# A change to a kernel

A Trainium2 kernel in raw Bass. Each change is traced through the code before it is run; then its result is given, and at the end why.

## The inputs

From the reference program:

~~~python
kernel_name = 'mk_metaformer_d2_conv_nhwc1024_r4_0cff22'
~~~

The reference program's inputs, by name, type and shape:

~~~text
x: float32 [4, 24, 16, 256]
L0_conv_W_qkv: float32 [256, 768]
L0_conv_W_proj: float32 [256, 256]
L0_conv_b_proj: float32 [256]
L0_ffn_gate_w: float32 [256, 8]
L0_ffn_gate_b: float32 [8]
L0_ffn_w1: float32 [8, 256, 1024]
L0_ffn_b1: float32 [8, 1024]
L0_ffn_w2: float32 [8, 1024, 256]
L0_ffn_b2: float32 [8, 256]
L1_conv_W_qkv: float32 [256, 768]
L1_conv_W_proj: float32 [256, 256]
L1_conv_b_proj: float32 [256]
L1_ffn_router_w: float32 [256, 8]
L1_ffn_W1: float32 [8, 256, 1344]
L1_ffn_b1: float32 [8, 1344]
L1_ffn_W2: float32 [8, 672, 256]
L1_ffn_b2: float32 [8, 256]
~~~

## The kernel

This version passes the check below. Parts that the changes do not touch are left out, as marked.

~~~python
from contextlib import ExitStack
import concourse.bass as bass
from concourse import mybir
F32 = mybir.dt.float32
F32R = mybir.dt.float32r
BF16 = mybir.dt.bfloat16
I32 = mybir.dt.int32
ALU = mybir.AluOpType
ACT = mybir.ActivationFunctionType
AX = mybir.AxisListType
P = 128
B, N, PIX, C = 4, 24, 16, 256
BN = B * N
TOKENS = B * N * PIX
TILES = TOKENS // P
KC = C // P
HEADS, HD = 16, 16
HPH = P // HD
GROUP = 4
HGROUPS = HEADS // GROUP
NPT = P // PIX
E, TOPK = 8, 2
PAIRS = TILES * TOPK
ACT_TILES = 8
MAX_BLOCKS = (TOKENS * TOPK + E * (P - 1)) // P
MIN_BLOCKS = TOKENS * TOPK // P
TABLE = MAX_BLOCKS + 3
TAB = MAX_BLOCKS + MAX_BLOCKS % 2
# ... lines 29 to 35 stand in the diff
PIECES = 4
NEG = -1.0e30
BIG_ROW = 4096
class Ffn:
    def __init__(self, wide, kt, kh, chunk):
        self.wide, self.kt, self.kh, self.chunk, self.chunks = wide, kt, kh, chunk, wide // chunk
        self.bias_row = int(kh < P)
        self.seed_wide = wide + (0 if self.bias_row else C)
FFN = [Ffn(wide=1024, kt=8, kh=128, chunk=512), Ffn(wide=1344, kt=6, kh=112, chunk=336)]
WORDS = [KC * f.wide + f.kt * C for f in FFN]
SLOT_WORDS = max(WORDS)
SEED_WIDE = max(f.seed_wide for f in FFN)
LN_EPS = (1e-6, 1e-5)
class LayerSems:
    def __init__(self, sem, L):
# ... lines 51 to 56 left out
        self.var = sem(f"var_{L}")
        self.std = sem(f"std_{L}")
# ... lines 59 to 90 left out
        self.tab = sem(f"tab_{L}")
# ... lines 92 to 107 left out
        if FFN[L].bias_row:
            self.bias_hot = sem(f"bias_hot_{L}")
        else:
            self.gated = sem(f"gated_{L}")
        self.e_sb = sem(f"e_sb_{L}")
        self.added = sem(f"added_{L}")
        self.y_moved = sem(f"y_moved_{L}")
        self.raw_ready = sem(f"raw_ready_{L}")
        self.first_hi = sem(f"first_hi_{L}")
        self.pool_split = sem(f"pool_split_{L}")
        self.w_hi = sem(f"w_hi_{L}")
        self.w_lo = sem(f"w_lo_{L}")
        self.moe_done = sem(f"moe_done_{L}")
def metaformer(nc, x, conv_w, ffn_w, out):
    with ExitStack() as ctx:
        def sb(name, shape, dt=F32):
            return ctx.enter_context(nc.sbuf_tensor(name, shape, dt))
# ... lines 125 to 127 left out
        bank = [banks[:, i, :] for i in range(8)]
        w_hi = sb("w_hi", [P, SLOTS, SLOT_WORDS], F32R)
        w_lo = sb("w_lo", [P, SLOTS, SLOT_WORDS], F32R)
        raw = sb("raw", [P, 2, SLOT_WORDS])
        with nc.sbuf_tensor("seed_rows", [P, SLOTS * SEED_WIDE], F32) as seed_rows:
            pass
        xres = sb("xres", [P, TILES, C])
        region_d = sb("region_d", [P, max(HEADS * BN, SLOTS * SEED_WIDE - TILES * C)])
        with nc.sbuf_tensor("region_a", [P, 4096], F32) as region_a:
            pass
        with nc.sbuf_tensor("onehot_blk", [P, PAIRS, 5, TAB], BF16) as onehot_blk:
            pass
# ... lines 140 to 146 left out
        with nc.sbuf_tensor("region_b", [P, KC * TOKENS], F32) as region_b:
            pass
# ... lines 149 to 158 left out
        probs = region_a[0:BN, 0:HEADS * BN].rearrange("p (h m) -> p h m", h=HEADS)
        qmask = region_a[:, 1536:1536 + HEADS * BN].rearrange("p (h n) -> p h n", h=HEADS)
        o_sb = region_a[0:BN, :].rearrange("p (q c) -> p q c", q=PIX)
        xnT = region_b[:, :].rearrange("p (k t) -> p k t", k=KC)
        outT = region_b[:, :].rearrange("p (k n q) -> p k n q", k=KC, q=PIX)
        v_sb = raw[0:BN, 1, 0:PIX * (C + E)].rearrange("p (q c) -> p q c", q=PIX)
# ... lines 165 to 177 stand in the diff
        logits = sb("logits", [P, TILES, E])
        all_ones = sb("all_ones", [P, P])
        b_col = sb("b_col", [P, KC])
        b_route = sb("b_route", [P, KC, E])
        b_logit = sb("b_logit", [P, E])
        wprojT = sb("wprojT", [P, KC, C])
# ... lines 184 to 187 left out
        past_io = expert_io[:, 2 * C + FFN[1].chunk * 2:]
# ... lines 189 to 219 left out
        silu_g = expert_io[:, 2 * C:2 * C + FFN[1].chunk * 2]
        last_hots = [raw[:, 1, n * TILES * P:(n + 1) * TILES * P].rearrange("p (i t) -> p i t", i=TILES) for n in range(2)]
        last_y = [raw[:, 1, (2 * TILES + 2 * n) * P:][:, 0:C] for n in range(2)]
# ... lines 223 to 228 left out
        other_batch = sb("other_batch", [B, GROUP, BN], BF16)
# ... lines 230 to 245 left out
        lay = [LayerSems(sem, L) for L in range(2)]
# ... lines 247 to 255 left out
        stat = sem("stat")
# ... lines 257 to 261 left out
        part_in = [sem(f"part_in{i}") for i in range(PIECES)]
# ... lines 263 to 266 left out
        def wait_xn(eng, s, tiles):
            eng.wait_ge(s.xn, min(tiles, ACT_TILES))
            if tiles > ACT_TILES:
                eng.wait_ge(s.xn_dve, tiles - ACT_TILES)
# ... lines 271 to 276 left out
        def col(tab, b):
            return tab[:, bass.ds(b, 1)] if register(b) else tab[:, b:b + 1]
        def blk_value(eng, v, value):
            return eng.tensor_tensor(onehot_blk[:, :, v, :].rearrange("p (k i) b -> p k i b", k=TOPK),
                                     blk_hot[:, :, :].rearrange("p (k i) b -> p k i b", k=TOPK),
                                     value.unsqueeze(3).to_broadcast([P, TOPK, TILES, TAB]), ALU.mult)
        def block_count(eng):
            return eng.value_load(tab_blocks[0:1, 0:1], min_val=0, max_val=MAX_BLOCKS - MIN_BLOCKS) + MIN_BLOCKS
        def steps(eng, begin, end_less, blocks, step):
            with eng.Fori(begin, MIN_BLOCKS - end_less) as b:
                step(b)
            with eng.Fori(MIN_BLOCKS - end_less, MAX_BLOCKS - end_less) as b:
                with eng.If(b + end_less < blocks):
# ... lines 290 to 292 left out
        def block_loop(eng, step, lead, tab=None, gates=None):
            blocks = block_count(eng)
# ... lines 295 to 298 left out
            if tab is not None:
                eng.wait_ge(tab, 3)
            steps(eng, 2, lead, blocks, step)
            for n in range(lead, 0, -1):
                step(blocks - n, ahead=False, left=n)
            step(blocks, ahead=False, last=True)
        def piece_range(eng, b):
            if not after(b, 2):
                return None
            first = eng.value_load(col(tab_pieces, b - 2), min_val=0, max_val=PIECES * (E - SLOTS))
            end = eng.value_load(col(tab_pieces, b - 1), min_val=0, max_val=PIECES * (E - SLOTS))
            return first, end
        def for_pieces(eng, pieces, split):
            if pieces is None:
                return
            first, end = pieces
            def piece(i):
                with eng.If(first + i < end):
                    split(first + i)
                    if i + 1 < PIECES:
# ... lines 319 to 322 left out
        def expert_views(w, L, slot):
            f = FFN[L]
            w1 = w[:, slot, 0:KC * f.wide].rearrange("p (k n) -> p k n", k=KC)
            w2 = w[0:f.kh + f.bias_row, slot, KC * f.wide:KC * f.wide + f.kt * C].rearrange("p (k n) -> p k n", k=f.kt)
            return w1, w2
        def seed_row(L, slot):
            wide = FFN[L].seed_wide
            return seed_rows[:, 0:SLOTS * wide].rearrange("p (s n) -> p s n", s=SLOTS)[:, slot, :]
        @block.sync
        def _(sp):
            def load_x(L, src):
                v = src.rearrange("(i p) c -> p i c", p=P)
                s = lay[L]
                for done, a, b in ((s.x_in0, 0, 2), (s.x_in1, 2, 4), (s.x_in2, 4, 8), (s.x_in3, 8, 12)):
                    sp.dma_start(xres[:, a:b, :], v[:, a:b, :]).then_inc(done, 16)
            def load_conv(L):
                w_qkv, w_proj, b_proj = conv_w[L]
                sp.dma_start(wqkv[:, :, 0:3 * C], w_qkv.rearrange("(k p) n -> p k n", p=P)).then_inc(lay[L].conv_in, 16)
                sp.dma_start(wproj[:, :, 0:C], w_proj.rearrange("(k p) n -> p k n", p=P)).then_inc(lay[L].conv_in, 16)
                sp.dma_start(bproj[:, :], b_proj.partition_broadcast(P)).then_inc(lay[L].conv_in, 16)
            def load_route(L):
                router, router_b = ffn_w[L][0:2]
                sp.dma_start(wroute[:, :, :], router.rearrange("(k p) n -> p k n", p=P)).then_inc(lay[L].route_in, 16)
                sp.dma_start(b_col[:, :], conv_w[L][2].rearrange("(k p) -> p k", p=P), allow_slow_non_contiguous=True).then_inc(lay[L].route_in, 16)
                if router_b is not None:
                    sp.dma_start(broute[:, :], router_b.partition_broadcast(P)).then_inc(lay[L].route_in, 16)
            def load_seed(L, e):
                row, wide = seed_row(L, e % SLOTS), FFN[L].wide
                sp.dma_start(row[:, 0:wide], ffn_w[L][3][e].partition_broadcast(P)).then_inc(seed_dma, 16)
                seeds[0] += 1
                if not FFN[L].bias_row:
                    sp.dma_start(row[:, wide:wide + C], ffn_w[L][5][e].partition_broadcast(P)).then_inc(seed_dma, 16)
                    seeds[0] += 1
            def seed_loaded():
                sp.wait_ge(seed_dma, 16 * seeds[0])
                sp.sem_inc(seed_in, 1)
            def load_expert(L, e, half):
                f = FFN[L]
                w1, w2 = expert_views(raw, L, half)
# ... lines 362 to 364 left out
                parts = ((w1[:, 0, :], src1[:, 0, :], f.wide), (w1[:, 1, :], src1[:, 1, :], KC * f.wide),
                         (w2[0:f.kh, 0:kt2, :], src2[:, 0:kt2, :], KC * f.wide + kt2 * C),
                         (w2[0:f.kh, kt2:, :], src2[:, kt2:, :], WORDS[L]))
                for part, (to, src, end) in enumerate(parts):
                    pieces = -(-end // (WORDS[L] // PIECES))
                    if e >= SLOTS + 2:
                        sp.wait_ge(lay[L].w_lo, PIECES * (e - 2) + pieces)
                        if pieces == -(-f.wide // (WORDS[L] // PIECES)):
                            load_seed(L, e - 2)
                    elif 1 <= e <= SLOTS:
                        sp.wait_ge(lay[L].pool_split, PIECES * (e - 1) + pieces)
                    bias = f.bias_row and part == 2
                    if e < SLOTS:
                        sp.dma_start(to, src).then_inc(part_in[part], 16)
                        if bias:
                            sp.dma_start(w2[f.kh:, 0, :], ffn_w[L][5][e:e + 1, :]).then_inc(part_in[part], 16)
                    else:
                        sp.dma_start(to, src).then_inc(raw_dma[half], 16)
                        loads[half] += 1
                        if bias:
                            sp.dma_start(w2[f.kh:, 0, :], ffn_w[L][5][e:e + 1, :]).then_inc(raw_dma[half], 16)
                            loads[half] += 1
                    if e >= SLOTS + 2 and pieces == -(-f.wide // (WORDS[L] // PIECES)):
                        seed_loaded()
            def expert_loaded(L, half):
                sp.wait_ge(raw_dma[half], 16 * loads[half])
                sp.sem_inc(lay[L].raw_ready, 1)
# ... lines 392 to 396 left out
            for L in range(2):
                s = lay[L]
                for e in range(SLOTS):
                    if (L, e) != (1, 0):
                        load_expert(L, e, 0)
                load_expert(L, SLOTS, 0)
                dst = (mid_dram, out_rows)[L].rearrange("(i p) c -> p i c", p=P)
                xn_v = xn_dram.rearrange("(i p) c -> p i c", p=P)
                for g in range(3):
                    sp.wait_ge(s.xn2, 4 * (g + 1))
                    sp.dma_start(xn_v[:, 4 * g:4 * g + 4, :], xn2[:, 4 * g:4 * g + 4, :]).then_inc(s.store, 16)
                    sp.dma_start(dst[:, 4 * g:4 * g + 4, :], xres[:, 4 * g:4 * g + 4, :]).then_inc(s.store, 16)
                sp.wait_ge(s.store, 6 * 16)
                load_seed(L, 0)
                seed_loaded()
                for e in range(1, SLOTS):
                    load_seed(L, e)
                for e in range(1, SLOTS):
                    seed_loaded()
                expert_loaded(L, 0)
                sp.wait_ge(s.gathered, 16)
                load_expert(L, SLOTS + 1, 1)
                expert_loaded(L, 1)
                if L == 0:
                    load_conv(1)
                    sp.wait_ge(s.lg, 1)
                    load_route(1)
                for e in range(SLOTS + 2, E):
                    load_expert(L, e, (e - SLOTS) % 2)
                    expert_loaded(L, (e - SLOTS) % 2)
                for e in range(E - 2, E):
                    sp.wait_ge(s.w_lo, PIECES * e + 1)
                    load_seed(L, e)
                    seed_loaded()
# ... lines 431 to 437 stand in the diff
            sp.sem_inc(lay[1].moe_done, 1)
        @block.gpsimd
        def _(pool):
            cc = [0]
            def made(ins):
                cc[0] += 1
# ... lines 444 to 459 left out
            made(pool.affine_select(out=other_batch[:, :, :], in_=other_batch[:, :, :], compare_op=ALU.is_ge, fill=NEG,
                                    base=0, pattern=[[0, GROUP], [1, BN]], channel_multiplier=-N))
            made(pool.affine_select(out=other_batch[:, :, :], in_=other_batch[:, :, :], compare_op=ALU.is_ge, fill=NEG,
                                    base=N - 1, pattern=[[0, GROUP], [-1, BN]], channel_multiplier=N))
            pool.sem_inc(const_done, 1)
# ... lines 465 to 476 left out
            if SLOT_WORDS > WORDS[0]:
                made(pool.memset(raw[:, :, WORDS[0]:SLOT_WORDS], 0.0))
# ... lines 479 to 483 left out
            pool.sem_inc(const_done, 1)
            for L in range(2):
                s = lay[L]
                w = WORDS[L] // PIECES
                for q in range(PIECES * SLOTS):
                    e, at = q // PIECES, slice((q % PIECES) * w, (q % PIECES + 1) * w)
                    pool.wait_ge(s.first_hi, q + 1)
                    pool.tensor_tensor(w_lo[:, e, at], raw[:, 0, at], w_hi[:, e, at].bitcast(F32), ALU.subtract
                                       ).then_inc(s.pool_split, 1)
                pool.wait_ge(s.pool_split, PIECES * SLOTS)
# ... lines 494 to 499 left out
                pool.wait_ge(s.tab, 1)
                def gather(b):
                    if after(b, 2):
# ... lines 503 to 506 left out
                        pool.sem_inc(rows_go, 1)
# ... lines 508 to 511 left out
                def scatter(b):
                    if after(b, 1):
                        pool.wait_ge(s.added, 16 * b)
                    else:
                        pool.wait_ge(s.tab, 3)
# ... lines 517 to 521 left out
                    pool.sem_inc(rows_go, 1)
                    pool.indirect_dma_start(out=acc, out_offset=bass.IndirectOffsetOnAxis(ap=scol[:, :], axis=0),
                                            in_=y_out, in_offset=None, bounds_check=TOKENS - 1,
                                            oob_is_err=False, compute_op=ALU.add).then_inc(s.added, 16)
# ... lines 526 to 531 left out
                def last_scatter(b):
                    pool.wait_ge(s.gathered, 16 * b)
                    pool.tensor_copy(gcol[:, :], col(scatter_tab, b)).then_inc(s.scol, 1)
                    pool.wait_ge(s.scol, b + 1)
                    pool.wait_ge(s.e_sb, b + 1)
                    pool.wait_ge(s.added, 16 * b)
                    pool.sem_inc(rows_go, 1)
                    pool.indirect_dma_start(out=acc, out_offset=bass.IndirectOffsetOnAxis(ap=gcol[:, :], axis=0),
                                            in_=xg, in_offset=None, bounds_check=TOKENS - 1,
                                            oob_is_err=False, compute_op=ALU.add).then_inc(s.added, 16)
# ... lines 542 to 576 stand in the diff
                        nc.scalar.activation(xn[:, i, :], xres[:, i, :], ACT.Identity,
                                             bias=less_mean[:, i:i + 1], scale=rstd[:, i:i + 1]).then_inc(s.xn, 1)
                deviations(0, 0)
                normalise(0)
                deviations(1, 0)
                deviations(2, 0)
                normalise(1)
                for j in range(6):
                    act.wait_ge(s.xnT_mm, j + 1)
                    nc.scalar.copy(pair_of(xnT, j),
                                   bank[XT_BANKS[j]][:, :].rearrange("p (i k t) -> p i k t", i=2, k=KC)
                                   ).then_inc(s.xnT, 1)
                def values_out(j):
                    if L == 1 and j == 0:
                        act.wait_ge(lay[0].store, 96)
                    for q in (2 * j, 2 * j + 1):
                        act.wait_ge(s.v_mm, q + 1)
                        nc.scalar.copy(v_sb[:, q, :], bank[V_BANKS[q % 3]][0:BN, 0:C + E]).then_inc(s.v, 1)
                def exponentials(g):
                    act.wait_ge(s.sub, g + 1)
                    for h in range(GROUP * g, GROUP * (g + 1)):
                        o = (h - GROUP * g) * BN
                        exps = nc.scalar.activation(probs[:, h, :], bank[g][0:BN, o:o + BN], ACT.Exp,
                                                    bias=less_max[:, h:h + 1], accum_out=row_sum[:, h:h + 1])
                    exps.then_inc(s.expd, 1)
                def attn_out(g):
                    act.wait_ge(s.aT_mm, g + 1)
# ... lines 604 to 627 stand in the diff
                values_out(7)
# ... lines 629 to 635 stand in the diff
                        act.wait_ge(s.aT_mm, HGROUPS)
                    nc.scalar.copy(o_sb[:, :, 2 * HD * j:2 * HD * (j + 1)].rearrange("p q (h d) -> p h q d", h=2),
# ... lines 638 to 644 stand in the diff
                for j in range(0, 8, 2):
# ... lines 646 to 652 stand in the diff
                    if g == 2:
                        act.wait_ge(s.std, 6)
                        nc.scalar.activation(table_out[:, 2 * L + 1:2 * L + 2], std[:, 0:1], ACT.Exp)
                    act.wait_ge(s.rstd, 4 + g)
                    for i in range(4 * g, 4 * g + 4):
                        nc.scalar.activation(xn2[:, i, :], xres[:, i, :], ACT.Identity,
                                             bias=less_mean[:, i:i + 1], scale=rstd[:, i:i + 1]).then_inc(s.xn2, 1)
# ... lines 660 to 663 left out
                act.wait_ge(s.tab, 2)
                half = f.kt // 2
                def xT_high(b):
# ... lines 667 to 669 left out
                    nc.scalar.copy(xT_hi[:, :, :], bank[7][:, 0:C].rearrange("p (k s) -> p k s", k=KC)
# ... lines 671 to 673 left out
                def seed(b, e):
# ... lines 675 to 677 left out
                    nc.scalar.copy(banks[:, 0:f.chunks, 0:f.chunk],
                                   seed_row(L, e % SLOTS)[:, 0:f.wide].rearrange("p (c n) -> p c n", c=f.chunks)
                                   ).then_inc(s.seeded, 1)
                def split(q, b):
                    act.wait_ge(s.e_mm, b - 1)
                    act.wait_ge(s.raw_ready, q // PIECES + 1)
                    w = WORDS[L] // PIECES
                    at = bass.ds((q % PIECES) * w, w)
                    nc.scalar.copy(w_hi[:, (q // PIECES) % SLOTS, at], raw[:, (q // PIECES) % 2, at]
                                   ).then_inc(s.w_hi, 1)
                def step(b, ahead=True, last=False, left=0):
                    if after(b, 1):
                        for j in range(2):
                            act.wait_ge(s.hT_mm, 2 * b - 1 + j)
                            if f.bias_row and not register(b) and b == 1 and j == 0:
                                nc.scalar.copy(hT_hi[96:P, 0, :], bias_rows[96:P, 0, :]).then_inc(s.bias_hot, 1)
                                nc.scalar.copy(hT_lo[96:P, 0, :], bias_rows[96:P, 1, :]).then_inc(s.bias_hot, 1)
# ... lines 695 to 697 left out
                            nc.scalar.copy(hT_hi[0:f.kh, half * j:half * (j + 1), :],
                                           bank[4 + j][0:f.kh, 0:half * P].rearrange("p (k s) -> p k s", s=P)
                                           ).then_inc(s.hT_hi, 1)
                    if last:
# ... lines 702 to 720 left out
                        e_next = expert_of(b + 1)
                        pieces = piece_range(act, b)
                    xT_high(b + 1)
                    seed(b + 1, e_next)
                    for_pieces(act, pieces, lambda q: split(q, b))
                act.wait_ge(swept, 4 * (L + 1))
# ... lines 727 to 736 stand in the diff
                def chain(ins):
                    nchain[0] += 1
                    ins.then_inc(dve_chain, 1)
                    dve.wait_ge(dve_chain, nchain[0])
                def sums_of(tiles):
# ... lines 742 to 756 stand in the diff
                    chain(nc.vector.reciprocal(rstd[:, tiles], std[:, tiles]))
                    nc.vector.scalar_tensor_tensor(out=less_mean[:, tiles], in0=mean_var[:, tiles, 0], scalar=-1.0,
                                                   in1=rstd[:, tiles], op0=ALU.mult, op1=ALU.mult).then_inc(s.rstd, 1)
                def normalise(i, dst, done):
                    nc.vector.tensor_scalar(dst[:, i, :], xres[:, i, :], mean_var[:, i, 0:1], rstd[:, i:i + 1],
                                            ALU.subtract, ALU.mult).then_inc(done, 1)
                if L == 1:
                    dve.wait_ge(lay[0].std, 6)
                    dve.wait_ge(lay[0].xn2, TILES)
                    dve.wait_ge(lay[0].moe_done, 1)
                def x_here(j):
                    dve.wait_ge((s.x_in0, s.x_in1, s.x_in2, s.x_in2, s.x_in3, s.x_in3)[j], 16)
                    if L == 1:
                        tiles = slice(2 * j, 2 * j + 2)
                        dve.wait_ge(rows_mm, j + 1)
                        nc.vector.tensor_tensor(xres[:, tiles, :], xres[:, tiles, :],
                                                bank[XT_BANKS[j]][:, :].rearrange("p (i c) -> p i c", i=2), ALU.add
                                                ).then_inc(rows_added, 1)
                        dve.wait_ge(rows_added, j + 1)
                    sums_of(range(2 * j, 2 * j + 2))
                for g in range(3):
                    x_here(2 * g)
# ... lines 779 to 785 stand in the diff
                    normalise(i, xn, s.xn_dve)
                dve.wait_ge(fold_mm, FOLD_MM * L + 1)
                dve.wait_ge(s.route_in, 48 if L == 0 else 32)
                centred = wqkv[:, :, 3 * C:3 * C + E]
                nc.vector.scalar_tensor_tensor(out=centred, in0=bank[5][:, 0:E].unsqueeze(1).to_broadcast([P, KC, E]),
                                               scalar=-1.0 / C, in1=wroute[:, :, :], op0=ALU.mult, op1=ALU.add
                                               ).then_inc(fold, 1)
                dve.wait_ge(fold, FOLD * L + 1)
                for k in range(KC):
                    nc.vector.tensor_scalar(b_route[:, k, :], centred[:, k, :], b_col[:, k:k + 1], None, ALU.mult
# ... lines 796 to 798 left out
                for j in range(6):
                    dve.wait_ge(s.xnT, j + 1)
                    nc.vector.tensor_reduce(xm[:, 2 * j:2 * j + 2, :, :].rearrange("p i k n -> p (i k n)"),
                                            bank[XT_BANKS[j]][:, :].rearrange("p (n q) -> p n q", q=PIX), AX.X, ALU.add
# ... lines 803 to 806 left out
                for k in range(KC):
                    nc.vector.tensor_tensor(qmask[:, HPH * k:HPH * (k + 1), :],
                                            qk[:, 0, k, :].unsqueeze(1).to_broadcast([P, HPH, BN]),
                                            q_mask[:, :].unsqueeze(2).to_broadcast([P, HPH, BN]),
                                            ALU.mult).then_inc(s.qm, 1)
                def heads(g):
# ... lines 813 to 821 stand in the diff
                    chain(nc.vector.reciprocal(row_sum[:, heads(g)], row_sum[:, heads(g)]))
                    nc.vector.tensor_tensor(probs[:, heads(g), :], probs[:, heads(g), :],
                                            row_sum[:, heads(g)].unsqueeze(2).to_broadcast([BN, GROUP, BN]),
                                            ALU.mult).then_inc(s.attn, 1)
                dve.wait_ge(s.conv_in, 48)
                wait_xn(dve, s, TILES)
# ... lines 828 to 842 left out
                for g in range(3):
                    tiles = slice(4 * g, 4 * g + 4)
                    nc.vector.tensor_tensor(xres[:, tiles, :], xres[:, tiles, :],
                                            bproj[:, :].unsqueeze(1).to_broadcast([P, 4, C]), ALU.add).then_inc(s.b_added, 1)
# ... lines 847 to 858 left out
                dve.wait_ge(s.std, 3)
# ... lines 860 to 868 left out
                chain(nc.vector.tensor_tensor(x_logits[:, :, :], x_logits[:, :, :], tiles_bc(std[:, :]), ALU.mult))
                chain(nc.vector.tensor_tensor(x_logits[:, :, :], x_logits[:, :, :], experts_bc(b_logit[:, :]), ALU.add))
                def add_projected(j):
                    dve.wait_ge(s.y_mm, j + 1)
                    pair = slice(2 * (j % 4), 2 * (j % 4) + 2)
                    tiles = slice(2 * j, 2 * j + 2)
                    nc.vector.tensor_tensor(xres[:, tiles, :], xres[:, tiles, :], banks[:, pair, 0:C], ALU.add)
                    nc.vector.tensor_tensor(logits[:, tiles, :], x_logits[:, tiles, :], banks[:, pair, C:C + E], ALU.add
                                            ).then_inc(s.attn, 1)
                for j in range(6):
                    add_projected(j)
# ... lines 880 to 886 stand in the diff
                dve.wait_ge(s.rstd, 6)
                raw_logits = nc.vector.tensor_tensor(logits[:, :, :], logits[:, :, :], tiles_bc(rstd[:, :]), ALU.mult)
                if L == 0:
                    dve.wait_ge(const_done, 2)
                    chain(raw_logits)
                    raw_logits = nc.vector.tensor_tensor(logits[:, :, :], logits[:, :, :], experts_bc(broute[:, :]), ALU.add)
# ... lines 893 to 895 left out
                for k in range(TOPK):
                    chain(nc.vector.tensor_reduce(m_top[:, k, :], cur[:, :, :], AX.X, ALU.max))
                    chain(nc.vector.tensor_tensor(cand[:, :, :], cur[:, :, :], tiles_bc(m_top[:, k, :]), ALU.is_equal))
                    chain(nc.vector.tensor_tensor(cand[:, :, :], cand[:, :, :], experts_bc(expert_m8[:, :]), ALU.mult))
                    chain(nc.vector.tensor_reduce(i_top[:, k, :], cand[:, :, :], AX.X, ALU.min))
                    chain(nc.vector.tensor_tensor(pick[:, k, :, :].rearrange("p e i -> p i e"),
                                                  experts_bc(expert_m8[:, :]), tiles_bc(i_top[:, k, :]), ALU.is_equal))
                    if k == 0:
                        chain(nc.vector.scalar_tensor_tensor(out=lg2[:, :, :],
                                                             in0=pick[:, 0, :, :].rearrange("p e i -> p i e"),
                                                             scalar=NEG, in1=logits[:, :, :],
                                                             op0=ALU.mult, op1=ALU.add))
# ... lines 908 to 912 left out
                nc.vector.tensor_tensor(picked[:, :, :], pick[:, 0, :, :], pick[:, 1, :, :], ALU.add
# ... lines 914 to 918 left out
                chain(nc.vector.tensor_tensor_scan(incl[:, :, :].rearrange(flat), scan_keep[:, :, :].rearrange(flat),
                                                   total.rearrange(flat), 0.0, ALU.mult, ALU.add))
                chain(nc.vector.tensor_tensor(place[:, :, :], incl[:, :, :], from_here, ALU.add))
                chain(nc.vector.tensor_scalar(cnt_i[:, 0, :], incl[:, :, TILES - 1], float(P - 1), None, ALU.add))
                chain(nc.vector.tensor_scalar(cnt_i[:, 1, :], cnt_i[:, 0, :], 7, None, ALU.arith_shift_right))
                chain(nc.vector.tensor_scalar(nblk[:, :], cnt_i[:, 1, :], 1.0, None, ALU.max))
                chain(nc.vector.tensor_tensor_scan(endblk[:, :], scan_keep[:, 0, 1:1 + E], nblk[:, :], 0.0, ALU.mult, ALU.add))
                chain(nc.vector.tensor_tensor(base[:, :], endblk[:, :], nblk[:, :], ALU.subtract))
                chain(nc.vector.scalar_tensor_tensor(out=place[:, :, :], in0=base[:, :].unsqueeze(2)
                                                     .to_broadcast([P, E, TILES]), scalar=float(P),
                                                     in1=place[:, :, :], op0=ALU.mult, op1=ALU.add))
                chain(nc.vector.tensor_tensor(term[:, :, :, :], place[:, :, :].unsqueeze(1)
                                              .to_broadcast([P, TOPK, E, TILES]), pick[:, :, :, :], ALU.mult))
                chain(nc.vector.tensor_reduce(slot_f[:, :, :], term[:, :, :, :].rearrange("p k e i -> p k i e"),
                                              AX.X, ALU.add))
# ... lines 934 to 942 left out
                nc.vector.tensor_scalar(onehot_blk[:, :, 0, :], blk_hot[:, :, :], token_id[:, :], None, ALU.mult
# ... lines 944 to 946 left out
                for c in range(ROW_CHUNKS):
                    pairs = slice(c * step_rows, (c + 1) * step_rows)
# ... lines 949 to 954 left out
                chain(nc.vector.tensor_scalar(id_sb[:, 0, :], tokp[:, 0, :], -1.0, None, ALU.add))
                chain(nc.vector.tensor_tensor(id_sb[:, 0, :], id_sb[:, 0, :], tokp[:, 1, :], ALU.add))
                nc.vector.tensor_scalar(gather_tab[:, 0:TAB], id_sb[:, 0, :], 0.0, None, ALU.max).then_inc(s.tab, 1)
# ... lines 958 to 960 left out
                chain(nc.vector.tensor_reduce(blk_e[:, 0, :], blk_cmp[:, :, :], AX.X, ALU.add))
                chain(nc.vector.tensor_scalar(tab_e[:, :], blk_e[:, 0, :], float(E - 1), None, ALU.min))
                nc.vector.tensor_scalar(tab_blocks[:, :], endblk[0:1, E - 1:E], -float(MIN_BLOCKS), None, ALU.add
                                        ).then_inc(s.tab, 1)
                if L == 0:
                    dve.wait_ge(s.exp8, 2)
                    chain(nc.vector.tensor_reduce(small[:, 1, :], prob8[:, :, :], AX.X, ALU.add))
                else:
                    dve.wait_ge(s.exp8, 1)
                    chain(nc.vector.tensor_scalar(small[:, 1, :], small[:, 0, :], 1.0, None, ALU.add))
                chain(nc.vector.reciprocal(gate[:, 0, :], small[:, 1, :]))
                chain(nc.vector.tensor_tensor(gate[:, 1, :], small[:, 0, :], gate[:, 0, :], ALU.mult))
# ... lines 973 to 976 left out
                dve.wait_ge(s.pool_split, PIECES * SLOTS)
                dve.sem_inc(s.w_lo, PIECES * SLOTS)
# ... lines 979 to 983 left out
                def split(q):
                    dve.wait_ge(s.w_hi, q + 1)
                    w = WORDS[L] // PIECES
                    at = bass.ds((q % PIECES) * w, w)
                    slot = (q // PIECES) % SLOTS
                    nc.vector.tensor_tensor(w_lo[:, slot, at], raw[:, (q // PIECES) % 2, at],
                                            w_hi[:, slot, at].bitcast(F32), ALU.subtract).then_inc(s.w_lo, 1)
                def gate_bias(b):
# ... lines 992 to 995 left out
                    nc.vector.tensor_scalar(gated_bias[:, :], seed_row(L, e % SLOTS)[:, f.wide:f.wide + C],
                                            col(gate_tab, b), None, ALU.mult).then_inc(s.gated, 1)
                    dve.wait_ge(s.gated, b + 1)
# ... lines 999 to 1002 left out
                chain(nc.vector.tensor_scalar(free, tab_e[:, :], float(PIECES), float(PIECES * (E - SLOTS)), ALU.mult, ALU.min))
                chain(nc.vector.tensor_tensor_scan(done, ones[0:1, 0:TABLE], free, 0.0, ALU.add, ALU.min))
                chain(nc.vector.tensor_scalar(due, tab_e[:, 3:TABLE], float(PIECES), float(PIECES * (SLOTS - 1)),
                                              ALU.mult, ALU.subtract))
                chain(nc.vector.tensor_tensor(due, due, free[:, 0:TABLE - 3], ALU.min))
                chain(nc.vector.tensor_tensor(tab_pieces[:, 0:TABLE - 3], due, done[:, 0:TABLE - 3], ALU.max))
                chain(nc.vector.tensor_scalar(id_sb[:, 1, :], id_sb[:, 0, :], -1.0, float(BIG_ROW), ALU.is_equal, ALU.mult))
                chain(nc.vector.tensor_tensor(scatter_tab[:, 0:TAB], id_sb[:, 0, :], id_sb[:, 1, :], ALU.add))
                def gates():
# ... lines 1012 to 1014 left out
                    chain(nc.vector.tensor_tensor(id_sb[:, 1, :], id_sb[:, 1, :], gatep[:, 1, :], ALU.add))
                    nc.vector.tensor_tensor(gate_tab[:, 0:TAB], id_sb[:, 1, :], gatep[:, 2, :], ALU.add
                                            ).then_inc(s.tab, 1)
                    dve.wait_ge(s.tab, 3)
                def last_onehot(b, n):
                    nc.vector.scalar_tensor_tensor(out=last_rel[:, n, :], in0=tile_first[:, :], scalar=-1.0,
                                                   in1=col(id_sb[:, 0, :], b).to_broadcast([P, TILES]),
                                                   op0=ALU.mult, op1=ALU.add).then_inc(last_hot, 1)
# ... lines 1023 to 1026 left out
                def tables(b, ahead, last):
                    pieces = piece_range(dve, b) if ahead else None
                    if L == 0 and after(b, 1) and not last:
                        gate_bias(b - 1)
                    return pieces
                def step(b, ahead=True, last=False, left=0):
                    if after(b, 1):
                        for j in range(2):
                            dve.wait_ge(s.hT_hi, 2 * b - 1 + j)
                            part = slice(half * j, half * (j + 1))
# ... lines 1037 to 1040 left out
                    if L == 0:
                        pieces = tables(b, ahead, last)
                    if L == 1 and not last:
                        for j in range(2):
                            dve.wait_ge(s.silu, 2 * b + j + 1)
                            dve.wait_ge(s.h_mm, f.chunks * b + 3 + j)
                            nc.vector.tensor_tensor(h_sb[:, f.chunk * j:f.chunk * (j + 1)], bank[j][:, 0:f.chunk],
                                                    silu_g[:, f.chunk * j:f.chunk * (j + 1)], ALU.mult
# ... lines 1049 to 1051 left out
                    if L == 1:
                        pieces = tables(b, ahead, last)
                    if L == 0 and (last or left == 1):
                        last_onehot(b - 1, int(last))
                    if after(b, 1):
# ... lines 1057 to 1059 left out
                        rows = xg if last else y_sb(b - 1)
                        if L == 0 and (last or left == 1):
                            rows = last_y[int(last)]
                        if f.bias_row:
                            nc.vector.tensor_scalar(rows, bank[6][:, 0:C], col(gate_tab, b - 1), None,
                                                    ALU.mult).then_inc(s.e_sb, 1)
                        else:
                            nc.vector.scalar_tensor_tensor(out=rows, in0=bank[6][:, 0:C],
                                                           scalar=col(gate_tab, b - 1), in1=gated_bias[:, :],
                                                           op0=ALU.mult, op1=ALU.add).then_inc(s.e_sb, 1)
                    if L == 0 and left == 1:
# ... lines 1071 to 1075 left out
        def _(pe):
            def product(out, hi, lo, w_high, w_low, first, last, onto=False):
                pe.matmul(out, hi, w_high, start=first, stop=False, skip_group_check=onto)
                pe.matmul(out, hi, w_low, start=False, stop=False, skip_group_check=onto)
                return pe.matmul(out, lo, w_high, start=False, stop=last, skip_group_check=onto)
            def keep_busy(n, bank_no):
                for _ in range(n):
                    pe.matmul(bank[bank_no][:, :], busy_in[:, :],
                              busy_in[:, :].unsqueeze(1).to_broadcast([P, 512 // P, P]), start=True, stop=True)
# ... lines 1085 to 1088 left out
            for L in range(2):
# ... lines 1090 to 1112 left out
                def scores(g):
                    pe.wait_ge(s.qm, g // 2 + 1)
                    pe.matmul(bank[g][0:BN, 0:GROUP * BN], in_batch[:, :],
                              other_batch[:, :, :].rearrange("p h m -> p (h m)"), start=True, stop=False)
                    for h in range(GROUP * g, GROUP * (g + 1)):
                        o = (h - GROUP * g) * BN
                        mm = pe.matmul(bank[g][0:BN, o:o + BN], qmask[:, h, :], kT[:, h // HPH, :],
                                       start=False, stop=(h % GROUP == GROUP - 1))
                    mm.then_inc(s.s_mm, 1)
                def attn_transpose(g):
                    pe.wait_ge(s.attn, g + 1)
                    for h in range(GROUP * g, GROUP * (g + 1)):
                        o = (h - GROUP * g) * BN
# ... lines 1126 to 1159 left out
                for k in range(KC):
                    mm = pe.matmul(bank[5][:, KC * E:KC * E + E], all_ones[:, :], b_route[:, k, :],
# ... lines 1162 to 1203 left out
                keep_busy(BUSY_TOP, 7)
# ... lines 1205 to 1211 left out
                keep_busy(BUSY_LIST, 0)
# ... lines 1213 to 1224 left out
                keep_busy(BUSY_GATHER, 7)
                pe.wait_ge(s.tab, 2)
# ... lines 1227 to 1240 left out
                def first_product(b, e):
                    pe.wait_ge(s.xT_lo, b + 1)
                    pe.wait_ge(s.w_lo, e * PIECES + PIECES)
                    high, _ = expert_views(w_hi, L, e % SLOTS)
                    low, _ = expert_views(w_lo, L, e % SLOTS)
                    pe.wait_ge(s.seeded, b + 1)
                    for c in order:
                        cs = slice(c * f.chunk, (c + 1) * f.chunk)
# ... lines 1249 to 1262 left out
                def second_product(b, e):
                    _, high = expert_views(w_hi, L, e % SLOTS)
                    _, low = expert_views(w_lo, L, e % SLOTS)
                    if after(b, 1):
                        pe.wait_ge(s.e_sb, b)
                    for k in range(f.kt):
                        if k % half == 0:
                            pe.wait_ge(s.hT_lo, 2 * b + 1 + k // half)
                        rows = f.kh + (f.bias_row if k == 0 else 0)
# ... lines 1272 to 1283 left out
                blocks = block_count(pe)
                e_old, e_last = expert_of(blocks - 2), expert_of(blocks - 1)
# ... lines 1286 to 1295 left out
                pe.wait_ge(s.tab, 3)
                step(1)
                steps(pe, 2, 1, blocks, step)
                def last_rows(j, n):
                    for i in range(2):
                        mm = pe.matmul(bank[XT_BANKS[j]][:, i * C:(i + 1) * C], last_hots[n][:, 2 * j + i, :], last_y[n],
                                       start=(n == 0 and i == 0), stop=(n == 1 and i == 1))
                    return mm
                second_product(blocks - 2, e_old)
                h_transpose(blocks - 1)
# ... lines 1306 to 1322 stand in the diff
_INS = ['x', 'L0_conv_W_qkv', 'L0_conv_W_proj', 'L0_conv_b_proj', 'L0_ffn_gate_w', 'L0_ffn_gate_b', 'L0_ffn_w1',
        'L0_ffn_b1', 'L0_ffn_w2', 'L0_ffn_b2', 'L1_conv_W_qkv', 'L1_conv_W_proj', 'L1_conv_b_proj',
        'L1_ffn_router_w', 'L1_ffn_W1', 'L1_ffn_b1', 'L1_ffn_W2', 'L1_ffn_b2']
def kernel(**inputs):
    import numpy as _np
    import concourse.bacc as _bacc
# ... lines 1329 to 1343 left out
~~~

## The check

Each version is built for the chip and then run in the instruction-level simulator with its race detector on. The run must end, and the outputs must be finite and agree with the reference within bounds. A version can fail by a data race, a semaphore race, a deadlock, NaN or inf, wrong values, a read of memory that it has not written, or a refusal by the build. The simulator fills memory that was never written with NaN and refuses most reads of bytes that still belong to an earlier tile.

## Change 1, to the kernel above

~~~diff
--- before.py
+++ after.py
@@ -29,7 +29,7 @@
 ROW_CHUNKS = 4
 BUSY_LOAD, BUSY_TOP, BUSY_LIST, BUSY_GATHER, BUSY_LAYER, BUSY_LAST = 32, 28, 16, 12, 4, 4
 XT_BANKS = (2, 3, 7, 0, 1, 4)
-EARLY_PAIRS = 3
+EARLY_PAIRS = (1, 2)
 SLOTS = 3
 V_BANKS = (6, 7, 4)
 FOLD_MM, FOLD = 3, 7
@@ -165,13 +165,13 @@
         attnT = region_d[0:BN, 0:HEADS * BN].rearrange("p (h n) -> p h n", h=HEADS)
         kT = sb("kT", [P, KC, BN])
         xm = sb("xm", [P, TILES, KC, NPT])
-        row_max = sb("row_max", [BN, HEADS])
         less_max = sb("less_max", [BN, HEADS])
         row_sum = sb("row_sum", [BN, HEADS])
         stats = sb("stats", [P, TILES, 6])
         mean_var = sb("mean_var", [P, TILES, 2])
-        table_out = sb("table_out", [P, 4])
+        table_out = sb("table_out", [P, 5])
         std = sb("std", [P, TILES])
+        eps_col = sb("eps_col", [P, 2])
         rstd = sb("rstd", [P, TILES])
         less_mean = sb("less_mean", [P, TILES])
         xn2 = raw[:, 1, 0:TILES * C].rearrange("p (i c) -> p i c", i=TILES)
@@ -431,7 +431,11 @@
                 if L == 0:
                     sp.wait_ge(s.w_lo, PIECES * E)
                     load_expert(1, 0, 0)
-                    sp.wait_ge(s.moe_done, 1)
+                    sp.wait_ge(s.tab, 2)
+                    blocks = block_count(sp)
+                    sp.wait_ge(s.gated, blocks)
+                    sp.wait_ge(s.added, 16 * (blocks - 2))
+                    sp.sem_inc(s.moe_done, 1)
                     load_x(1, mid_dram)
             sp.wait_ge(lay[1].tab, 2)
             sp.wait_ge(lay[1].added, 16 * block_count(sp))
@@ -542,35 +546,31 @@
                 def step(b, ahead=True, last=False, left=0):
                     if ahead:
                         gather(b + 2)
-                    if L == 0 and left == 1:
-                        pool.wait_ge(s.added, 16 * (b - 1))
-                        pool.wait_ge(s.gated, b + 1)
-                        pool.sem_inc(s.moe_done, 1)
-                    elif L == 0 and last:
-                        pass
-                    elif last:
+                    if L == 0 and (last or left == 1):
+                        return
+                    if last:
                         last_scatter(b - 1)
                     elif after(b, 1):
                         scatter(b - 1)
                 block_loop(pool, step, 2)
         @block.scalar
         def _(act):
+            def high_pieces(L, p, end):
+                s, f = lay[L], FFN[L]
+                w = WORDS[L] // PIECES
+                for q in range(p, end):
+                    at = slice((q % PIECES) * w, (q % PIECES + 1) * w)
+                    there = (1 + (f.bias_row and q % PIECES == 2)) * (q // PIECES + 1)
+                    act.wait_ge(part_in[q % PIECES], 16 * (SLOTS * L + there))
+                    nc.scalar.copy(w_hi[:, q // PIECES, at], raw[:, 0, at]).then_inc(s.first_hi, 1)
             for L in range(2):
                 s, f = lay[L], FFN[L]
+                def first_high(p, end):
+                    high_pieces(L, p, end)
                 def deviations(g, second):
                     act.wait_ge(s.var, TILES * second + 4 * (g + 1))
-                    nc.scalar.activation(std[:, 4 * g:4 * g + 4], mean_var[:, 4 * g:4 * g + 4, 1], ACT.Sqrt
-                                         ).then_inc(s.std, 1)
-                def first_high(p, end):
-                    for q in range(p, end):
-                        w = WORDS[L] // PIECES
-                        at = slice((q % PIECES) * w, (q % PIECES + 1) * w)
-                        there = (1 + (f.bias_row and q % PIECES == 2)) * (q // PIECES + 1)
-                        act.wait_ge(part_in[q % PIECES], 16 * (SLOTS * L + there))
-                        nc.scalar.copy(w_hi[:, q // PIECES, at], raw[:, 0, at]).then_inc(s.first_hi, 1)
-                if L == 1:
-                    act.wait_ge(lay[0].h, 2 * block_count(act))
-                    nc.scalar.activation(table_out[:, 2:3], all_ones[:, 0:1], ACT.Sqrt)
+                    nc.scalar.activation(std[:, 4 * g:4 * g + 4], mean_var[:, 4 * g:4 * g + 4, 1], ACT.Sqrt,
+                                         bias=eps_col[:, second:second + 1]).then_inc(s.std, 1)
                 def normalise(g):
                     act.wait_ge(s.rstd, g + 1)
                     for i in range(4 * g, 4 * g + 4):
@@ -604,24 +604,26 @@
                     nc.scalar.copy(attnT[:, GROUP * g:GROUP * g + GROUP, :],
                                    bank[g][0:BN, 0:GROUP * BN].rearrange("p (h n) -> p h n", h=GROUP)
                                    ).then_inc(s.aT, 1)
-                first_high(0, 1)
+                if L == 0:
+                    first_high(0, 1)
                 values_out(0)
-                first_high(1, 2)
+                first_high(*((1, 2), (4, 5))[L])
                 values_out(1)
-                first_high(2, 3)
+                first_high(*((2, 3), (5, 6))[L])
                 values_out(2)
-                first_high(3, 4)
+                first_high(*((3, 4), (6, 7))[L])
                 exponentials(0)
                 exponentials(1)
                 values_out(3)
-                first_high(4, 5)
+                first_high(*((4, 5), (7, 8))[L])
                 exponentials(2)
                 values_out(4)
                 exponentials(3)
                 values_out(5)
                 attn_out(0)
                 attn_out(1)
-                first_high(5, 6)
+                if L == 0:
+                    first_high(5, 6)
                 values_out(6)
                 attn_out(2)
                 attn_out(3)
@@ -629,7 +631,7 @@
                 act.wait_ge(fold, FOLD * (L + 1))
                 act.dma_start(x_logits_dram.rearrange("(n q) e -> n q e", q=PIX), v_logits[:, :, :]
                               ).then_inc(scores_dma, 16)
-                first_high(6, 8)
+                first_high(*((6, 8), (8, 9))[L])
                 for j in range(0, 8, 2):
                     act.wait_ge(s.av_mm, j + 1)
                     if j == 0:
@@ -638,7 +640,7 @@
                                    bank[j % 4][0:BN, :].rearrange("p (h q d) -> p h q d", h=2, q=PIX)
                                    ).then_inc(s.o_act, 1)
                     if j < 4:
-                        first_high(8 + j // 2, 9 + j // 2)
+                        first_high(8 + L + j // 2, 9 + L + j // 2)
                 act.wait_ge(scores_dma, 16 * (2 * L + 1))
                 act.dma_start(x_logits[:, :, :], x_logits_dram.rearrange("(i p) e -> p i e", p=P)
                               ).then_inc(scores_dma, 16)
@@ -646,7 +648,7 @@
                     act.wait_ge(s.oT_mm, j + 1)
                     nc.scalar.copy(outT[:, j // 4, :, 4 * (j % 4):4 * (j % 4) + 4].rearrange("p n q -> p q n"),
                                    bank[4 + j % 4][:, 0:4 * BN].rearrange("p (q n) -> p q n", q=4)).then_inc(s.o_act, 1)
-                first_high(10, 12)
+                first_high(10 + L, 12)
                 nc.scalar.activation(table_out[0:BN, 2 * L:2 * L + 1], row_sum[:, 0:1], ACT.Sqrt)
                 for g in range(3):
                     deviations(g, 1)
@@ -727,10 +729,15 @@
                 seed(0, expert_of(0))
                 xT_high(0)
                 block_loop(act, step, 1, s.tab)
+                if L == 0:
+                    high_pieces(1, 0, PIECES)
+                    nc.scalar.activation(table_out[:, 4:5], all_ones[:, 0:1], ACT.Sqrt)
         @block.vector
         def _(dve):
             nc.vector.memset(busy_in[:, :], 0.0).then_inc(busy_ready, 1)
             nc.vector.memset(all_ones[:, :], 1.0).then_inc(busy_ready, 1)
+            for n in range(2):
+                nc.vector.memset(eps_col[:, n:n + 1], LN_EPS[n])
             nchain, nstat = [0], [0]
             for L in range(2):
                 s, f = lay[L], FFN[L]
@@ -742,15 +749,10 @@
                     for i in tiles:
                         nc.vector.bn_stats(stats[:, i, :], xres[:, i, :]).then_inc(stat, 1)
                     nstat[0] += len(tiles)
-                def stats_of(tiles, eps):
+                def stats_of(tiles):
                     dve.wait_ge(stat, nstat[0])
                     for i in tiles:
-                        nc.vector.bn_aggr(mean_var[:, i, :], stats[:, i, :]).then_inc(stat, 1)
-                    nstat[0] += len(tiles)
-                    dve.wait_ge(stat, nstat[0])
-                    a, b = tiles[0], tiles[-1] + 1
-                    nc.vector.tensor_scalar(mean_var[:, a:b, 1], mean_var[:, a:b, 1], eps, None,
-                                            ALU.add).then_inc(s.var, len(tiles))
+                        nc.vector.bn_aggr(mean_var[:, i, :], stats[:, i, :]).then_inc(s.var, 1)
                 def reciprocals(g, second):
                     dve.wait_ge(s.std, 3 * second + g + 1)
                     tiles = slice(4 * g, 4 * g + 4)
@@ -779,7 +781,7 @@
                     if g >= 1:
                         reciprocals(g - 1, 0)
                     x_here(2 * g + 1)
-                    stats_of(range(4 * g, 4 * g + 4), LN_EPS[0])
+                    stats_of(range(4 * g, 4 * g + 4))
                 reciprocals(2, 0)
                 dve.wait_ge(s.rstd, 3)
                 for i in range(ACT_TILES, TILES):
@@ -813,9 +815,8 @@
                     return slice(GROUP * g, GROUP * (g + 1))
                 def sm_front(g):
                     dve.wait_ge(s.s_mm, g + 1)
-                    chain(nc.vector.tensor_reduce(row_max[:, heads(g)], bank[g][0:BN, 0:GROUP * BN]
-                                                  .rearrange("p (h m) -> p h m", h=GROUP), AX.X, ALU.max))
-                    nc.vector.tensor_scalar(less_max[:, heads(g)], row_max[:, heads(g)], -1.0, None, ALU.mult
+                    nc.vector.tensor_reduce(less_max[:, heads(g)], bank[g][0:BN, 0:GROUP * BN]
+                                            .rearrange("p (h m) -> p h m", h=GROUP), AX.X, ALU.max, negate=True
                                             ).then_inc(s.sub, 1)
                 def sm_back(g):
                     dve.wait_ge(s.expd, g + 1)
@@ -880,7 +881,7 @@
                     dve.wait_ge(s.attn, HGROUPS + j + 1)
                     sums_of(range(2 * j, 2 * j + 2))
                     if j % 2 == 1:
-                        stats_of(range(2 * j - 2, 2 * j + 2), LN_EPS[1])
+                        stats_of(range(2 * j - 2, 2 * j + 2))
                     if j in (2, 4):
                         reciprocals(j // 2 - 1, 1)
                 reciprocals(2, 1)
@@ -1306,17 +1307,18 @@
                 if L == 0:
                     pe.wait_ge(last_hot, 2)
                     pe.wait_ge(s.e_sb, blocks - 1)
-                    for j in range(EARLY_PAIRS):
+                    for j in range(EARLY_PAIRS[0]):
                         last_rows(j, 0)
                 else:
                     keep_busy(BUSY_LAST, 3)
                 second_product(blocks - 1, e_last)
                 if L == 0:
-                    keep_busy(BUSY_LAST, 5)
+                    for j in range(*EARLY_PAIRS):
+                        last_rows(j, 0)
                     pe.wait_ge(last_hot, 4)
                     pe.wait_ge(s.e_sb, blocks)
                     for j in range(6):
-                        if j >= EARLY_PAIRS:
+                        if j >= EARLY_PAIRS[1]:
                             last_rows(j, 0)
                         last_rows(j, 1).then_inc(rows_mm, 1)
                     keep_busy(BUSY_LAYER, 5)
~~~

### Trace

1. Hunks in order.
- `EARLY_PAIRS` becomes `(1, 2)`; touches PE use of banks 2, 3 and 7.
- `row_max` goes, `table_out` grows to 5 columns, `eps_col` [P, 2] is new.
- SP waits on `tab`, `gated` and `added`, then raises `moe_done` itself.
- Pool's `step` returns early for L = 0 when `last or left == 1`.
- ACT gets `high_pieces`; `deviations` takes `eps_col` as bias; the L = 1 opening wait on `lay[0].h` and its Sqrt go.
- The `first_high` indices differ per layer.
- After L0's block loop, ACT runs `high_pieces(1, 0, PIECES)` and a Sqrt into `table_out[:, 4:5]`.
- DVE sets `eps_col`; `bn_aggr` increments `s.var` directly; `sm_front` becomes one reduce with `negate=True`.
- PE tail: early rows are redistributed and `keep_busy(BUSY_LAST, 5)` goes.

2. Space: `row_max` frees 64 bytes per partition; `eps_col` and the extra column add 12. Column 4 is inside [P, 5].

3. Is `eps_col` written before ACT reads it? The two memsets carry no increment. ACT first reads after `act.wait_ge(s.var, ... 4)`, raised by `bn_aggr` instructions issued later on DVE. The Trainium skill makes VectorE's queue strict FIFO and has each operation drain before an unskipped next one starts, and many operations, each waited for through `stat`, lie between. The completion of `bn_aggr` therefore covers the memsets. The bias is a [128, 1] fp32 SBUF operand, which the ScalarE page allows. Column 0 holds 1e-6, column 1 holds 1e-5, as the old `LN_EPS[0]` and `LN_EPS[1]` calls did; sqrt(var + eps) is unchanged.

4. Do the `stat` and `var` counts agree? For g = 0, four `bn_stats` raise `stat` to 4 and `nstat` is 4. Four `bn_aggr` raise `var` to 4, and `deviations(0, 0)` wants 4. At g = 2 it is 12. On the second pass the waits are 16, 20, 24 against 12 + 4 per call. `stat` now counts only `bn_stats`, and so does `nstat`, so later waits match. `reciprocals` reads the mean after `s.std`, which ACT raises after `s.var`; the removed `stat` wait is covered. Closed.

5. Is the fused maximum right? The reduce reads one PSUM operand and writes fp32 SBUF `less_max`, legal for VectorE. The negation must apply to the reduced result. The Trainium skill does not state the option's meaning; negating the inputs would give minus the minimum, and the -1e30 mask would then overflow Exp. The name on a reduce fits a negated result, so a small doubt stays. The wait `s.sub` still follows the only write.

6. Does SP replace Pool's `moe_done` correctly? The old Pool step at b = blocks - 1 waited for `added` 16*(blocks - 2) and `gated` blocks. SP waits for exactly those. With blocks = 24, Pool's left = 2 step runs `scatter(21)`, so scatters 0 to 21 make 22, and 16*22 is reached. SP reads `tab_blocks` after `tab` reaches 2, whose second increment is on the `tab_blocks` write. DVE rewrites it in L1 only after `moe_done`, so after SP's load. Pool's last reads of its tables precede the scatter whose completion SP awaits. Closed for those.

7. Can `load_x(1)` overwrite seed rows aliased with `xres` while ACT still reads them? ACT's last `seed(blocks - 1)` is issued in its step blocks - 2, before its `hT_hi` copies of step blocks - 1. DVE waits for those `hT_hi` values in step blocks - 1. The line of the last `gate_bias` is left out, but the required `gated` value is the old one. The printed wait thus carries the same order as before.

8. Does `high_pieces(1, 0, 4)` overwrite `w_hi` slot 0 while PE uses it? `nblk` is at least 1, so the last block belongs to expert 7, slot 1. Block blocks - 2 may be expert 6, slot 0. PE runs `second_product(blocks - 2, e_old)`, then `h_transpose(blocks - 1)`. ACT's last step waits for `hT_mm` 2*blocks - 1 and 2*blocks. The TensorE page says matmuls complete in program order, so slot 0's last reads are over. DVE's reads of slot 0 for the low parts are over too: SP waits for `w_lo` 32 before `load_expert(1, 0, 0)`, and ACT waits for that load. Slot 1, still read by the last product, is not written here; a slot holds 4224 words and four pieces of 1056 fill slot 0 exactly.

9. Part counts: for L = 1, q = 0 waits `part_in[0]` for 16*(3 + 1) = 64. L0 gives 48 and the new load 16. q = 2 waits 16*(3 + 2) = 80: 48 + 32 with the bias row. Both are reachable without any L1 work from ACT, so no cycle.

10. Pool then reaches L1 early and writes `w_lo` slot 0 after `first_hi` 1 to 4. PE's reads of `w_lo` slot 0 end by the same `hT_mm` wait, and DVE's writes by `w_lo` 32. Slots 1 and 2 wait for `first_hi` of 5 and above, raised in L1 after `xnT` work that depends on DVE's `rows_mm`, hence on PE's last product. L1 writes of `gcol` and `scol` follow the L1 `tab`, after `moe_done`. Lines 494 to 499 are left out, but stand after `pool_split` 12.

11. Are all pieces produced? L0: 0, 1, 2, 3, 4, 5, 6-7, 8, 9, 10-11. L1: 0-3 early, then 4, 5, 6, 7, 8, 9, 10, 11. For q = 4, SP loads expert 1 once `pool_split` covers expert 0, all of which the early copies feed. For q = 8, expert 2's first part needs `pool_split` 6, fed by pieces 4 and 5. No cycle.

12. PE tail: j = 0 (bank 2) starts before the last second product, j = 1 (bank 3) after it, and j = 2 to 5 (banks 7, 0, 1, 4) in the loop. Each bank gets n = 0 once, with `start` only at i = 0, then n = 1. The second half's matmul finds clear bits and overwrites, as the PSUM page requires. The waits on `last_hot` 2 and `e_sb` blocks - 1 precede both early pairs. The removed matmuls fed no reader and carried no semaphore.

13. The removed `lay[0].h` wait held all of ACT's L1 work, but ACT's last L0 step already waits for `hT_mm` 2*blocks, which PE raises only after waiting for `h` 2*blocks; so it added no order, for that work or for the Sqrt warm-up. The new warm-up reads `all_ones`, set at the very start, and writes its own column.

14. The riskiest new access is the early overwrite of weight slot 0, closed by `act.wait_ge(s.hT_mm, 2 * b - 1 + j)` in the last step together with SP's `w_lo` wait. No fault was found; the remaining doubts are the meaning of `negate` and left-out lines. The forecast is a pass.

Verdict before the run: it passes the check (chance of passing: 87 in 100).

### Result

The version passed the check. It also gave the right result on a Trainium2 chip.

## Why change 1 passed

A near version deadlocked:

~~~text
DeadlockException: Deadlock detected!
simulate(): machine quiescent with 57 timeline(s) still parked — deadlock:
  core 0 I-1677: parked on SemWait { wait: SyncWait { sync_type: semaphore, id: 173, ant_name: Some("var_1"), wait_mode: sem_ge_imm, wait_value: Some(4), wait_reg: None }, receive_overhead_ns: 8 }
  core 0 I-203: parked on SemWait { wait: SyncWait { sync_type: semaphore, id: 159, ant_name: Some("added_0"), wait_mode: sem_ge_reg, wait_value: None, wait_reg: Some("SP_tmp_200") }, receive_overhead_ns: 0 }
[cut]
~~~

From that version to this one:

~~~diff
--- before.py
+++ after.py
@@ -435,5 +435,5 @@
                     blocks = block_count(sp)
                     sp.wait_ge(s.gated, blocks)
-                    sp.wait_ge(s.added, 16 * (blocks - 1))
+                    sp.wait_ge(s.added, 16 * (blocks - 2))
                     sp.sem_inc(s.moe_done, 1)
                     load_x(1, mid_dram)
~~~

The easiest place to break was the move of `moe_done` from Pool to SP. In layer 0 Pool's `step` now returns at `if L == 0 and (last or left == 1)`, so only steps 1 to blocks - 2 run `scatter(b - 1)`. These are scatters 0 to blocks - 3, or blocks - 2 in all, each adding 16 to `added`. `sp.wait_ge(s.added, 16 * (blocks - 2))` asks for exactly that total. The last two blocks' rows reach layer 1 through PE's `last_rows` instead.

The near version waited for `16 * (blocks - 1)`, one scatter more than Pool issues. With blocks = 24 that is 368 against a reachable 352. Its message shows a register wait on `added_0` (`SP_tmp_200`), likely this line; the register's value is not printed. SP then never raises `moe_done` or runs `load_x(1, mid_dram)`. DVE's `dve.wait_ge(lay[0].moe_done, 1)` holds back layer 1's statistics, and the wait for `var_1` to reach 4 stays parked, likely ACT's `deviations(0, 0)`. The deciding rule comes from the code: a wait may not exceed the increments its producer issues.

The trace in hindsight. The forecast was right. Step 6 decided it: scatters 0 to 21 make 22, so `added` reaches 352 for 24 blocks, as SP asks.

Step 11 is false for layer 0: "expert 2's first part needs `pool_split` 6". There `f.wide` is 1024 and a piece is 1024 words, so the need is 4 + 1 = 5; 6 holds for layer 1. No cycle follows either way.

Step 3 has "each operation drain before an unskipped next one starts"; the VectorE page says an instruction that is not held starts earlier, and that DRAIN is no visibility fence. What remains between is the four `bn_stats` of layer 0's first group, waited for through `stat`; that is not the "many operations" of step 3.

Step 7 leaned on left-out `gate_bias` lines, step 10 on left-out Pool lines. The pass settles step 5's doubt about `negate`.

To carry over. When a completion signal moves to another engine and the producer's last loop steps are dropped, count the increments the remaining steps issue and compare that total with the new wait.
